# Move of the second-MLP bias and rectification in the node update from the row layout to the transposed layout

A Trainium2 kernel in raw Bass, reviewed for correctness before it was run.

## The reference

~~~python
import numpy as np
import jax
import jax.numpy as jnp
def _softmax(x, axis=-1):
    return jax.nn.softmax(x, axis=axis)
def _gelu(x):
    return jax.nn.gelu(x, approximate=True)
def _silu(x):
    return jax.nn.silu(x)
def _sigmoid(x):
    return jax.nn.sigmoid(x)
def _layernorm(x, axis=-1, eps=1e-05):
    m = jnp.mean(x, axis=axis, keepdims=True)
    v = jnp.var(x, axis=axis, keepdims=True)
    return (x - m) / jnp.sqrt(v + eps)
def _scatter_add(tgt, idx, src, axis=0):
    return tgt.at[idx].add(src)
def _segment_sum(src, seg, n):
    return jax.ops.segment_sum(src, seg, n)
kernel_name = 'mk_gnn_preln_d2_gnn_r8_92948c'
def setup_inputs(seed: int=0):
    np.random.seed(seed)
    _w = jnp.asarray
    def _rec_inputs():
        import jax
        import jax.numpy as jnp
        _gk = jax.random.key(seed)
        x = -0.0009044 + 1 * jax.random.normal(jax.random.fold_in(_gk, 1), (12500, 32), jnp.float32)
        src = jax.random.randint(jax.random.fold_in(_gk, 2), (400000,), 0, 12500, jnp.int32)
        dst = jnp.minimum((12500 * jax.random.uniform(jax.random.fold_in(_gk, 3), (400000,)) ** 2.0).astype(jnp.int32), 99999)
        _o = jnp.argsort(dst, stable=True)
        src = src[_o]
        dst = dst[_o]
        edge_attr_16 = 0.000196303 + 1.00016 * jax.random.normal(jax.random.fold_in(_gk, 12), (400000, 16), jnp.float32)
        edge_attr_32 = -9.77346e-05 + 0.999888 * jax.random.normal(jax.random.fold_in(_gk, 13), (400000, 32), jnp.float32)
        return (x, src, dst, edge_attr_16, edge_attr_32)
    x, src, dst, edge_attr_16, edge_attr_32 = _rec_inputs()
    def _L0_gnn_setup():
        import jax, jax.numpy as jnp
        import numpy as np
        N = 6250
        E = 200000
        DN = 32
        DE = 16
        DI = DN + DE
        DH = 2 * DI
        def _linear_params(key, fan_in, fan_out, dtype=jnp.float32):
            k1, k2 = jax.random.split(key)
            bound = 1.0 / np.sqrt(fan_in)
            w = jax.random.uniform(k1, (fan_in, fan_out), dtype, -bound, bound)
            b = jax.random.uniform(k2, (fan_out,), dtype, -bound, bound)
            return (w, b)
        key = jax.random.key(seed)
        ks = jax.random.split(key, 7)
        x = jax.random.normal(ks[0], (N, DN), dtype=jnp.float32)
        edge_index = jax.random.randint(ks[1], (2, E), 0, N, dtype=jnp.int64)
        edge_attr = jax.random.normal(ks[2], (E, DE), dtype=jnp.float32)
        w1a, b1a = _linear_params(ks[3], DI, DH)
        w1b, b1b = _linear_params(ks[4], DH, DH)
        w2a, b2a = _linear_params(ks[5], DN + DH, DI)
        w2b, b2b = _linear_params(ks[6], DI, DN)
        return {'x': x, 'edge_index': edge_index, 'edge_attr': edge_attr, 'w1a': w1a, 'b1a': b1a, 'w1b': w1b, 'b1b': b1b, 'w2a': w2a, 'b2a': b2a, 'w2b': w2b, 'b2b': b2b}
    _L0_gnn_all = _L0_gnn_setup()
    _L0_gnn_in = {k: v for k, v in _L0_gnn_all.items() if k in ('w1a', 'b1a', 'w1b', 'b1b', 'w2a', 'b2a', 'w2b', 'b2b')}
    del _L0_gnn_all
    def _L1_gnn_setup():
        import jax, jax.numpy as jnp
        import numpy as np
        N_NODES = 6250
        N_EDGES = 200000
        D_FEAT = 32
        key = jax.random.key(seed)
        k1, k2, k3, k4 = jax.random.split(key, 4)
        node_feat = jax.random.normal(k1, (N_NODES, D_FEAT), dtype=jnp.float32)
        edge_feat = jax.random.normal(k2, (N_EDGES, D_FEAT), dtype=jnp.float32)
        eps = jnp.zeros((1,), dtype=jnp.float32)
        src = jax.random.randint(k3, (N_EDGES,), 0, N_NODES, dtype=jnp.int64)
        dst = jax.random.randint(k4, (N_EDGES,), 0, N_NODES, dtype=jnp.int64)
        return {'node_feat': node_feat, 'edge_feat': edge_feat, 'eps': eps, 'src': src, 'dst': dst}
    _L1_gnn_all = _L1_gnn_setup()
    _L1_gnn_in = {k: v for k, v in _L1_gnn_all.items() if k in ('eps',)}
    del _L1_gnn_all
    return {'x': x, 'src': src, 'dst': dst, 'edge_attr_16': edge_attr_16, 'edge_attr_32': edge_attr_32, 'L0_gnn_w1a': _L0_gnn_in['w1a'], 'L0_gnn_b1a': _L0_gnn_in['b1a'], 'L0_gnn_w1b': _L0_gnn_in['w1b'], 'L0_gnn_b1b': _L0_gnn_in['b1b'], 'L0_gnn_w2a': _L0_gnn_in['w2a'], 'L0_gnn_b2a': _L0_gnn_in['b2a'], 'L0_gnn_w2b': _L0_gnn_in['w2b'], 'L0_gnn_b2b': _L0_gnn_in['b2b'], 'L1_gnn_eps': _L1_gnn_in['eps']}
def reference(x, src, dst, edge_attr_16, edge_attr_32, L0_gnn_w1a, L0_gnn_b1a, L0_gnn_w1b, L0_gnn_b1b, L0_gnn_w2a, L0_gnn_b2a, L0_gnn_w2b, L0_gnn_b2b, L1_gnn_eps):
    import jax
    import jax.numpy as jnp
    def _L0_gnn_ref(x, edge_index, edge_attr, w1a, b1a, w1b, b1b, w2a, b2a, w2b, b2b):
        import jax, jax.numpy as jnp
        import numpy as np
        N = 6250
        E = 200000
        DN = 32
        DE = 16
        DI = DN + DE
        DH = 2 * DI
        def _linear_params(key, fan_in, fan_out, dtype=jnp.float32):
            k1, k2 = jax.random.split(key)
            bound = 1.0 / np.sqrt(fan_in)
            w = jax.random.uniform(k1, (fan_in, fan_out), dtype, -bound, bound)
            b = jax.random.uniform(k2, (fan_out,), dtype, -bound, bound)
            return (w, b)
        row = edge_index[0]
        col = edge_index[1]
        h = jnp.concatenate([x[row], edge_attr], axis=1)
        h = jnp.maximum(h @ w1a + b1a, 0.0)
        h = h @ w1b + b1b
        s = jax.ops.segment_sum(h, col, num_segments=x.shape[0])
        cnt = jax.ops.segment_sum(jnp.ones((col.shape[0],), x.dtype), col, num_segments=x.shape[0])
        agg = s / jnp.maximum(cnt, 1.0)[:, None]
        h2 = jnp.concatenate([x, agg], axis=1)
        h2 = jnp.maximum(h2 @ w2a + b2a, 0.0)
        return h2 @ w2b + b2b
    def _L1_gnn_ref(node_feat, edge_feat, eps, src, dst):
        import jax, jax.numpy as jnp
        import numpy as np
        N_NODES = 6250
        N_EDGES = 200000
        D_FEAT = 32
        m = jax.nn.relu(node_feat[src] + edge_feat)
        neigh = jax.ops.segment_sum(m, dst, num_segments=node_feat.shape[0])
        return (1.0 + eps[0]) * node_feat + neigh
    edge_index = jnp.stack([src, dst])
    h = jnp.maximum(_layernorm(x, axis=-1), 0.0)
    x = x + _L0_gnn_ref(h, edge_index, edge_attr_16, L0_gnn_w1a, L0_gnn_b1a, L0_gnn_w1b, L0_gnn_b1b, L0_gnn_w2a, L0_gnn_b2a, L0_gnn_w2b, L0_gnn_b2b)
    h = jnp.maximum(_layernorm(x, axis=-1), 0.0)
    x = x + _L1_gnn_ref(h, edge_attr_32, L1_gnn_eps, src, dst)
    return x
_drawn_inputs = setup_inputs
def setup_inputs(seed=0):
    import zlib
    import numpy as np
    out = dict(_drawn_inputs(seed))
    spreads = {}
    factors = {'edge_attr_16': 8.0,
     'L0_gnn_w1a': 8.0,
     'L0_gnn_b1a': 33.149,
     'L0_gnn_w1b': 6.31,
     'L0_gnn_b1b': 51.679,
     'L0_gnn_b2a': 30.821,
     'L0_gnn_b2b': 7.765}
    for name, (base, spread) in spreads.items():
        noise = np.random.default_rng([zlib.crc32(name.encode()), seed]).standard_normal(out[name].shape)
        drawn = base * np.exp(spread * noise) if base else spread * noise
        out[name] = jnp.asarray(drawn.astype(out[name].dtype))
    for name, factor in factors.items():
        out[name] = (out[name] * factor).astype(out[name].dtype)
    return out
~~~

## The kernel before

This version passed the check below.

Parts that the change does not touch are left out, as marked.

~~~python
from collections import namedtuple
from contextlib import ExitStack
import concourse.bass as bass
from concourse import mybir
P = 128
WINDOW = 48
WINDOW_SHARE_BITS = 16
WINDOW_SHARE = -(-(1 << WINDOW_SHARE_BITS) // WINDOW)
TILES = 5
CHUNK = TILES * P
SLOTS = 5
ROW_PAD = SLOTS
PIECE = 14
PITCH = 16
PIECE_SHARE_BITS = 16
PIECE_SHARE = -(-(1 << PIECE_SHARE_BITS) // PIECE)
PICK_SLOTS = (0, 1, 2, 3, 4)
LN_EPS = 1e-5
F32 = mybir.dt.float32
F32R = mybir.dt.float32r
I32 = mybir.dt.int32
ALU = mybir.AluOpType
ACT = mybir.ActivationFunctionType
AX = mybir.AxisListType
Pick = namedtuple("Pick", "slot tile row place")
PICK_TABLE = (Pick(0, 4, 1, 0), Pick(1, 4, 2, 1), Pick(1, 3, 0, 5), Pick(2, 4, 3, 2), Pick(3, 4, 4, 3),
              Pick(3, 3, 5, 6), Pick(4, 4, 6, 4))
PICK_ROWS = len(PICK_TABLE)
LAYER_PICKS = ((tuple(pick for pick in PICK_TABLE if pick.tile == TILES - 1),) * 2,
               (PICK_TABLE, PICK_TABLE))
BATCH_SLOTS = ((0, 1), (2, 3), (4,))
BATCH_OF_SLOT = (0, 0, 1, 1, 2)
# ... lines 33 to 39 left out
def before(turn, even_count, odd_count):
    passed = even_count * ((turn.offset + 1) // 2) + odd_count * (turn.offset // 2)
    return (even_count + odd_count) * turn.half + passed
def spread(ap, count, axis):
    shape = list(ap.shape)
    shape.insert(axis, count)
# ... lines 46 to 51 left out
def gnn_kernel(nc, x, src_cols, src_picks, dst_cols, dst_rows, edge16, edge32, w1a, b1a, w1b_t, b1b,
               w2a, b2a, w2b, b2b, eps, out):
    N, D = x.shape
    EDGE_ROWS = edge16.shape[1]
    D_EDGE = EDGE_ROWS // TILES
    PICK_ROW = P - D
    CHUNKS = edge16.shape[0]
    H1 = b1a.shape[0]
    H2 = b2a.shape[0]
    NP = 125
    BLOCKS = N // NP
    ITERS = CHUNKS // SLOTS
    SUMS = H1 + 1
    H2C = H2 + 1
    R_PAD = 64
    PSUM_COLS = 512
    LN_BLOCKS = 20
    LN_STEPS = BLOCKS // LN_BLOCKS
    GROUP = P // D
    GROUPS = BLOCKS // GROUP
    STEP_GROUPS = LN_BLOCKS // GROUP
    ROW_SLOTS = 4
    BATCH = 4
    BATCHES = BLOCKS // BATCH
    PAIRS = BATCH // 2
    AHEAD = 3
    PIECES = BLOCKS // PIECE
    HIGH_BITS = 12
    SUMMANDS = 2 * D + 2
    OUT_PARTS = 5
    LATE_ENDS = (20, 40, 60, 80, 92, 100)
    PLACES = ITERS * PICK_ROWS
    SUM_COLS = max(N + 2 * WINDOW, P * BLOCKS)
    WIDES = 3
    LINED = 4
    SPLIT_ROWS = (slice(0, 112), slice(112, NP))
# ... lines 88 to 96 left out
    projected_rows = nc.dram_tensor("projected_rows", [N, H1], F32, kind="Internal").ap()
    hidden_rows = nc.dram_tensor("hidden_rows", [N, D], F32, kind="Internal").ap()
    base_rows = nc.dram_tensor("base_rows", [ITERS, ROW_PAD], I32, kind="Internal").ap()
    base_line = nc.dram_tensor("base_line", [ITERS, SLOTS], F32, kind="Internal").ap()
    owner_rows = nc.dram_tensor("owner_rows", [ITERS, PICK_ROWS, P], F32, kind="Internal").ap()
    assert ROW_PAD == SLOTS
    far_rows = nc.dram_tensor("far_rows", [ITERS, ROW_PAD], I32, kind="Internal").ap()
    with ExitStack() as ctx:
        def sb(name, shape, dt=F32, scope=None):
            return (scope or ctx).enter_context(nc.sbuf_tensor(name, shape, dt))
        def sem(name):
            return ctx.enter_context(nc.semaphore(name))
        nodes = sb("nodes", [P, BLOCKS, D])
        hidden = sb("hidden", [P, BLOCKS, D])
        part_high = sb("part_high", [P, BLOCKS * D], F32R)
        part_low = sb("part_low", [P, BLOCKS * D], F32R)
        stats = sb("stats", [P, 4, BLOCKS])
        sums = sb("sums", [P, SUM_COLS])
        w_edge = sb("w_edge", [P, TILES, H1])
        w1b_ext_t = sb("w1b_ext_t", [P, SUMS])
        w2a_low = sb("w2a_low", [P, H2])
        w_mean = sb("w_mean", [P, P])
        w_out = sb("w_out", [P, GROUP, D])
        bias_self = sb("bias_self", [P, H2])
        eps_col = sb("eps_col", [P, 1])
        one_eps = sb("one_eps", [P, 1])
        ln_eps = sb("ln_eps", [P, 1])
        zero_col = sb("zero_col", [P, 1])
        ident = sb("ident", [P, P])
        window_i = sb("window_i", [P, WINDOW], I32)
        window_f = sb("window_f", [P, WINDOW])
        piece_i = sb("piece_i", [P, PIECES], I32)
        minus_piece = sb("minus_piece", [P, PIECES])
        sources = sb("sources", [P, CHUNKS, TILES], I32)
        destinations = sb("destinations", [P, CHUNKS, TILES], I32)
        offsets = destinations[:, :, :].bitcast(F32)
# ... lines 133 to 158 left out
        owner_in = sb("owner_in", [P, PICK_ROWS, P])
        wide_rows = [sb(f"wide_rows{s}", [P, P]) for s in range(WIDES)]
        bank = [ctx.enter_context(nc.psum_tensor(f"bank{k}", [P, PSUM_COLS], F32)) for k in range(8)]
        gathers_in = [[sem(f"gather_in{layer}_{k}") for k in range(SLOTS)] for layer in range(2)]
        bounds_in = sem("bounds_in")
        rows_in = sem("rows_in")
        opened = sem("opened")
        ramps_ready = sem("ramps_ready")
        destinations_in = sem("destinations_in")
        mean_weights_in = sem("mean_weights_in")
        late_weights_in = sem("late_weights_in")
        N_MEAN_WEIGHTS = 3
        N_LATE_WEIGHTS = 6
        far_staged = sem("far_staged")
        far_edge_in = sem("far_edge_in")
        far_multiplied = sem("far_multiplied")
        far_added = sem("far_added")
        far_moved = sem("far_moved")
        far_hot = sem("far_hot")
        far_window = sem("far_window")
        owners_out = sem("owners_out")
        owners_in = [[sem("owners_in0")], [sem(f"owners_in1_{parity}") for parity in range(2)]]
        x_view = x.rearrange("(p b) f -> p b f", b=BLOCKS)
        out_view = out.rearrange("(p b) f -> p b f", b=BLOCKS)
        projected_view = projected_rows.rearrange("(p b) f -> p b f", b=BLOCKS)
        hidden_view = hidden_rows.rearrange("(p b) f -> p b f", b=BLOCKS)
        SCRATCH_EDGES = CHUNKS * TILES
        SCRATCH_ROWS = SCRATCH_EDGES + SLOTS * CHUNK
        SCRATCH = SCRATCH_ROWS + 5 * PLACES
# ... lines 188 to 196 left out
        FIRST_CODES = 4
# ... lines 198 to 200 left out
        ROWS_MOVED = 16 * len(SPLIT_ROWS)
# ... lines 202 to 215 left out
        def centre(dve, step, s, blocks_of=ln_blocks):
            b = blocks_of(step)
            mean, total = stats[0:NP, 0, b], stats[0:NP, 1, b]
            nc.vector.tensor_reduce(total, nodes[0:NP, b, :], AX.X, ALU.add).then_inc(s["totals"], 1)
            dve.wait_ge(s["totals"], step + 1)
            nc.vector.tensor_scalar(mean, total, 1.0 / D, None, ALU.mult).then_inc(s["averaged"], 1)
# ... lines 222 to 224 left out
        def add_squares(dve, squares, step, s, blocks_of=ln_blocks):
            dve.wait_ge(s["squared"], step + 1)
            b = blocks_of(step)
            nc.vector.tensor_reduce(stats[0:NP, 1, b], squares[0:NP, 0:b.stop - b.start, :], AX.X,
                                    ALU.add).then_inc(s["spreads"], 1)
        def scale(dve, step, s, blocks_of=ln_blocks):
            b = blocks_of(step)
# ... lines 232 to 294 left out
        def prepare(scope):
# ... lines 296 to 328 left out
            N_DIAGONALS = 2 * GROUP
            N_EDGE_WEIGHTS = TILES + 2
            LEAD = 2
            CODE_STEP = LN_STEPS - 2
            TURN_CODES_AFTER = GROUPS - 3
# ... lines 334 to 336 left out
            def moved(g):
                count = sum(by_scalar(h) == by_scalar(g) for h in range(g + 1))
                return (moved_by_scalar if by_scalar(g) else moved_by_vector), count
            def copy_projected(copy, on, g, done):
                on.wait_ge(products, g + 1)
                if g >= ROW_SLOTS:
# ... lines 343 to 345 left out
            with nc.Block() as block:
                @block.sync
                def _(sp):
# ... lines 349 to 359 left out
                    sp.dma_start(w1b_ext_t[0:H1, 0:H1], w1b_t).then_inc(mean_weights_in, 16)
                    sp.dma_start(w1b_ext_t[0:H1, H1:SUMS], b1b.unsqueeze(1)).then_inc(mean_weights_in, 16)
                    sp.dma_start(w2a_low[0:H1, :], w2a[D:D + H1, :]).then_inc(mean_weights_in, 16)
                    sp.dma_start(sources[:, :, :], src_cols).then_inc(sources_in, 16)
# ... lines 364 to 378 left out
                def _(act):
                    def copy_turned(g):
                        act.wait_ge(turned, g + 1)
                        if g >= 2:
                            act.wait_ge(self_products, g - 1)
                        nc.scalar.copy(hidden_t[:, g % 2, 0:NP], bank[g % 2][:, 0:NP]).then_inc(turned_copied, 1)
                    def copy_self(g):
                        act.wait_ge(self_products, g + 1)
# ... lines 387 to 429 left out
                def _(pool):
# ... lines 431 to 446 left out
                    pool.wait_ge(fills, 1 + WIDES)
                    nc.gpsimd.memset(w_mean[H1:SUMS, H2:H2C], 1.0).then_inc(tail_fills, 1)
                    pool.wait_ge(tail_fills, 1)
                    nc.gpsimd.memset(sums[:, SCRATCH:SUM_COLS], 0.0).then_inc(tail_fills, 1)
# ... lines 451 to 457 left out
                def _(pe):
                    pe.wait_ge(ident_ready, 1)
                    def turn(g):
                        pe.wait_ge(normed, g * GROUP // LN_BLOCKS + 1)
                        if g >= 2:
                            pe.wait_ge(turned_copied, g - 1)
                        nc.tensor.transpose(bank[g % 2][:, 0:NP],
                                            hidden[0:NP, g * GROUP:(g + 1) * GROUP, :].rearrange("p b f -> p (b f)"),
                                            ident[0:NP, 0:NP]).then_inc(turned, 1)
                    turn(0)
                    for g in range(GROUPS):
                        if g + 1 < GROUPS:
                            turn(g + 1)
                        if g == 0:
                            pe.wait_ge(diagonals_in, 16 * N_DIAGONALS)
                        pe.wait_ge(turned_copied, g + 1)
                        if g >= 2:
                            done, count = moved(g - 2)
# ... lines 476 to 495 left out
                def _(dve):
# ... lines 497 to 503 left out
                    def divide():
                        dve.wait_ge(division, 2)
                        nc.vector.tensor_scalar(whole, picked_source, 1.0 / BLOCKS, 0.5 / BLOCKS - 0.5, ALU.mult,
                                                ALU.add).then_inc(division, 1)
                        dve.wait_ge(division, 3)
                        nc.vector.scalar_tensor_tensor(out=rest, in0=whole, scalar=float(-BLOCKS), in1=picked_source,
                                                       op0=ALU.mult, op1=ALU.add).then_inc(division, 1)
                    def correct():
                        dve.wait_ge(division, 4)
                        nc.vector.tensor_scalar(carry, rest, float(BLOCKS), None, ALU.is_ge).then_inc(division, 1)
                        dve.wait_ge(division, 5)
                        nc.vector.scalar_tensor_tensor(out=block_of, in0=carry, scalar=float(-BLOCKS), in1=rest,
                                                       op0=ALU.mult, op1=ALU.add).then_inc(division, 1)
                    def encode():
                        dve.wait_ge(division, 6)
                        nc.vector.tensor_tensor(rest, whole, carry, ALU.add).then_inc(division, 1)
                        nc.vector.tensor_scalar(picked_source, block_of, float(PIECE_SHARE), None, ALU.mult
                                                ).then_inc(division, 1)
# ... lines 522 to 525 left out
                        nc.vector.tensor_single_scalar(picked_source, picked_source, float(PIECES - 1), ALU.min
                                                       ).then_inc(division, 1)
                        dve.wait_ge(division, 10)
                        nc.vector.scalar_tensor_tensor(out=whole.bitcast(F32), in0=rest, scalar=float(PIECES),
                                                       in1=picked_source, op0=ALU.mult, op1=ALU.add
                                                       ).then_inc(codes_ready, 1)
                    def place():
                        nc.vector.scalar_tensor_tensor(out=places[:, :, :].rearrange("p i r -> p (i r)"),
                                                       in0=picked_source, scalar=float(-PIECE), in1=block_of,
                                                       op0=ALU.mult, op1=ALU.add).then_inc(places_ready, 1)
                    nc.vector.memset(ln_eps[:, :], LN_EPS).then_inc(ln_eps_ready, 1)
                    nc.vector.memset(zero_col[:, :], 0.0)
                    nc.vector.memset(edges[64:PICK_ROW, :, 0:P], 1.0)
                    dve.wait_ge(counted, 2)
                    nc.vector.tensor_copy(window_f[:, :], window_i[:, :])
                    nc.vector.tensor_scalar(minus_piece[:, :], piece_i[:, :], -1.0, None, ALU.mult)
                    for step in range(LEAD):
                        dve.wait_ge(x_in[step], ROWS_MOVED)
                        centre(dve, step, norm)
                    for step in range(LEAD):
                        add_squares(dve, squares[step % 2], step, norm)
                        scale(dve, step, norm)
                    for step in range(LN_STEPS):
                        ahead = step + LEAD
                        for n, g in enumerate(groups_of(step)):
# ... lines 551 to 575 left out
        def sum_near_windows(layer, scope):
# ... lines 577 to 588 left out
            PICKS = [len(some) for some in picks]
            ROUND = sum(PICKS)
            NBATCHES = len(BATCH_SLOTS)
# ... lines 592 to 652 left out
            if layer == 0:
                LOOK, SELECT = 3, 3
# ... lines 655 to 657 left out
            else:
                LOOK, SELECT = 2, 1
                pick_home = [0, 1, 2, 5, 6, 0, 1, 2, 5, 6, 0, 1, 2, 5]
                ROW_BANK = 7
# ... lines 662 to 673 left out
            GEN_STEP = (0, 1, 3) if layer == 0 else (0, 2, 4)
# ... lines 675 to 702 left out
            def lined_rows(q):
                flat = messages[:, :, :].rearrange("p t n -> p (t n)")
                first = q % LINED * BATCH * NP
                return flat[:, first:first + BATCH * NP].rearrange("p (b n) -> p b n", n=NP)
            def line_up(copy, engine, q, done):
                if q >= LINED:
                    engine.wait_ge(turned, q - LINED + 1)
                copy(lined_rows(q), sums[:, 0:N].rearrange("f (p b) -> f b p", b=BLOCKS)[
                    :, q * BATCH:(q + 1) * BATCH, :]).then_inc(done, 1)
            FIRST, BEFORE_LAST, LAST = Turn(0, 0), Turn(0, ITERS - 2), Turn(0, ITERS - 1)
            HALVES = (ITERS - 1) // 2
            with nc.Block(no_gpsimd_drain=True) as block:
                @block.sync
                def _(sp):
                    def exchange_bounds():
# ... lines 718 to 724 left out
                        sp.dma_start(bases[:, :], base_rows.rearrange("i s -> (i s)").unsqueeze(0)
                                     ).then_inc(bounds_in, 16)
                        sp.dma_start(fars[:, :], far_rows.rearrange("i s -> (i s)").unsqueeze(0)
                                     ).then_inc(bounds_in, 16)
                    if layer == 0:
# ... lines 730 to 732 left out
                        sp.dma_start(edges[:, slots_of(0), :],
                                     edge32[0:SLOTS, :, :, :].rearrange("k p t d -> p k (t d)")).then_inc(edge_in, 16)
                    if layer == 0:
                        sp.wait_ge(owners_out, ROWS_MOVED)
                        load_owners(0, owner_in, owners_in[0][0])
                    else:
                        sp.wait_ge(hidden_read, 1)
                        load_owners(1, owners_of(Turn(0, 1)), owners_in[1][1])
                    if layer == 0:
                        sp.dma_start(destinations[:, :, :], dst_cols).then_inc(destinations_in, 16)
                        exchange_bounds()
                        sp.dma_start(eps_col[:, :], eps.partition_broadcast(P)).then_inc(late_weights_in, 16)
                        sp.dma_start(bias_self[:, :], b2a.partition_broadcast(P)).then_inc(late_weights_in, 16)
                        for j in range(2):
                            sp.dma_start(w_out[j * R_PAD:j * R_PAD + H2, j, :], w2b).then_inc(late_weights_in, 16)
                            sp.dma_start(w_out[j * R_PAD + H2:j * R_PAD + H2C, j, :],
                                         b2b.unsqueeze(0)).then_inc(late_weights_in, 16)
                    if layer == 0:
                        with sp.Fori(0, ITERS - 1) as i:
                            sp.wait_ge(squares_up, NBATCHES * i + NBATCHES)
                            load_owners(i + 1, owner_in, owners_in[0][0])
                    else:
                        def load_second_next(turn):
                            i = number(turn)
                            sp.wait_ge(squares_up, NBATCHES * i + NBATCHES)
                            load_owners(i + 2, owners_of(turn), owners_in[1][odd(turn)])
                        with sp.Fori(0, HALVES - 1) as half:
# ... lines 760 to 762 left out
                    if layer:
                        for part in range(OUT_PARTS):
                            sp.wait_ge(joined, (part + 1) * BATCHES // OUT_PARTS)
                            move_rows(sp, lambda rows: out_view[rows, out_blocks(part), :],
                                      lambda rows: nodes[rows, out_blocks(part), :], stored)
# ... lines 768 to 892 left out
                def _(act):
# ... lines 894 to 910 left out
                    def copy_pick(n, turn):
                        slot = picks[odd(turn)][n].slot
                        act.wait_ge(picks_turned, picks_before(turn) + (n + ROUND + 1))
                        nc.scalar.copy(edge_t(slot, odd(turn))[PICK_ROW:P, :], bank[7][PICK_ROW:P, 0:P]
                                       ).then_inc(picks_copied, 1)
                    def rectify(k, turn):
                        if layer:
                            act.wait_ge(rows_split, chunks_before(turn) + (k + 1))
                            nc.scalar.activation(message_parts[:, k, :, 0:2 * D], message[k][:, :, 0:2 * D],
                                                 ACT.Relu).then_inc(rectified, 1)
                        else:
                            act.wait_ge(added, chunks_before(turn) + (k + SLOTS + 1))
# ... lines 923 to 925 left out
                            nc.scalar.activation(message[k][:, 0:tiles, 0:row], gathered_rows(k, row)[:, 0:tiles, :],
                                                 ACT.Relu).then_inc(rectified, 1)
                    def load_edges(turn):
                        i, slots = number(turn), slots_of(odd(turn))
# ... lines 930 to 978 left out
                def _(dve):
# ... lines 980 to 999 left out
                                                       WINDOW_SHARE_BITS, ALU.arith_shift_right
                                                       ).then_inc(bounds_ready, 1)
                    def find_offsets():
                        dve.wait_ge(bounds_in, 48)
                        dve.wait_ge(destinations_in, 16)
                        nc.vector.tensor_tensor(offsets, destinations[:, :, :],
                                                spread(base_all[:, :], TILES, 2), ALU.subtract).then_inc(offset_ready, 1)
                        dve.wait_ge(offset_ready, 1)
                    def finish_preparation():
                        nc.vector.tensor_reduce(far_max[:, :], fars[:, :], AX.X, ALU.max).then_inc(farthest, 1)
                        dve.wait_ge(late_weights_in, 16 * N_LATE_WEIGHTS)
                        nc.vector.tensor_scalar(one_eps[:, :], eps_col[:, :], 1.0, None, ALU.add)
                        nc.vector.tensor_tensor(self_part[0:NP, :, :], self_part[0:NP, :, :],
                                                spread(bias_self[0:NP, :], BLOCKS, 1), ALU.add)
                        dve.wait_ge(farthest, 1)
                        nc.vector.tensor_copy(far_flag[:, :], far_max[:, :])
                    def select(n, turn, early=False):
                        pick, place = picks[odd(turn)][n], place_in_round(n, turn)
                        placed = placed_rows[placed_home[place]]
                        done = picks_before(turn)
                        dve.wait_ge(pieces_summed, done + (n + ROUND + 1))
                        if early:
                            dve.wait_ge(picked, done + (n + ROUND + 1 - since(placed_home, place)))
                        if n == 0:
                            dve.wait_ge(laid_out, 2 * number(turn) + 2)
                        nc.vector.scalar_tensor_tensor(
                            out=placed[:, :, :], in0=spread(window_f[:, 0:PITCH], D, 1),
                            scalar=places_now[:, odd(turn), pick.place:pick.place + 1],
                            in1=bank[pick_home[place]][:, 0:PITCH * D].rearrange("p (f b) -> p f b", f=D),
# ... lines 1029 to 1032 left out
                        else:
                            rows = gathered_rows(pick.slot, row)[:, pick.tile, :]
                        nc.vector.tensor_reduce(rows, placed[:, :, :], AX.X, ALU.add).then_inc(picked, 1)
                    def mark(k, turn):
                        nc.vector.tensor_tensor(
                            onehot[k][:, :, :], spread(ramp[window_home(k, turn)], TILES, 1),
                            spread(offsets_now[:, odd(turn), k, :], WINDOW, 2), ALU.is_equal).then_inc(hot, 1)
                    def add_edges(k, turn):
                        counts = [16 * tiles_in(k, parity) for parity in range(2)]
# ... lines 1042 to 1053 left out
                        total = rows if layer == 0 else row_sums(k, turn)
                        nc.vector.tensor_tensor(total, rows, other, ALU.add).then_inc(added, 1)
                    def split_rows(k, turn):
                        rows = row_sums(k, turn)
# ... lines 1058 to 1069 left out
                    def add_window(k, turn, base):
                        dve.wait_ge(windows, chunks_before(turn) + (k + SLOTS + 1))
                        dve.wait_ge(summed, chunks_before(turn) + (k + SLOTS))
                        nc.vector.tensor_tensor(sums[0:width, bass.ds(base, WINDOW)],
                                                sums[0:width, bass.ds(base, WINDOW)],
                                                bank[window_home(k, turn)][0:width, 0:WINDOW],
                                                ALU.add).then_inc(summed, 1)
                    def lay_out(turn):
                        i, parity = number(turn), odd(turn)
# ... lines 1079 to 1115 left out
                    else:
                        nc.vector.scalar_tensor_tensor(out=nodes[0:NP, :, :], in0=hidden[0:NP, :, :],
                                                       scalar=one_eps[0:NP, 0:1], in1=nodes[0:NP, :, :],
                                                       op0=ALU.mult, op1=ALU.add).then_inc(hidden_read, 1)
                        nc.vector.memset(message_parts[:, :, :, 2 * D:SUMMANDS].bitcast(F32), 0.0)
                    if layer == 0:
# ... lines 1122 to 1143 left out
                    def join(q, half, done):
                        b = slice(q * BATCH, (q + 1) * BATCH)
                        turned_rows = bank[q % len(bank)][0:NP, 0:BATCH * P].rearrange("p (b n) -> p b n", n=P)
                        nc.vector.tensor_tensor(nodes[0:NP, b, :], nodes[0:NP, b, :],
                                                turned_rows[:, :, half * D:(half + 1) * D], ALU.add).then_inc(done, 1)
                    if layer:
                        for q in range(BATCHES + 1):
# ... lines 1151 to 1156 left out
        def sum_far_windows(layer):
# ... lines 1158 to 1168 left out
            def chunk_messages(i, k):
                chunk = SLOTS * i + k
                with nc.Block() as block:
# ... lines 1172 to 1201 left out
                    def _(dve):
# ... lines 1203 to 1211 left out
                        nc.vector.tensor_tensor(gathered_rows(0, row), gathered_rows(0, row), other,
                                                ALU.add).then_inc(added, 1)
                clear(staged, edge_in, multiplied, added)
            def add_window(base, w):
                with nc.Block() as block:
                    @block.vector
                    def _(dve):
                        nc.vector.tensor_scalar(far_offset[:, :], far_offset[:, :], float(-WINDOW), None,
                                                ALU.add).then_inc(moved, 1)
                        dve.wait_ge(moved, 1)
                        nc.vector.tensor_tensor(far_onehot, spread(window_f[:, :], TILES, 1),
                                                spread(far_offset[:, :], WINDOW, 2), ALU.is_equal).then_inc(hot, 1)
                        dve.wait_ge(window, 1)
                        first = nc.s_assert_within(base + w * WINDOW, 0, N - 1 + WINDOW)
# ... lines 1226 to 1253 left out
        def update_nodes(scope):
            inverse = sb("inverse", [P, 2, BATCH], scope=scope)
            update = sb("update", [P, AHEAD, BATCH, R_PAD], scope=scope)
            update_t = sb("update_t", [P, 2, PAIRS, P], scope=scope)
            lined_sums = sb("lined_sums", [P, LINED, BATCH, NP], scope=scope)
            flat_messages = messages[:, :, :].rearrange("p t n -> p (t n)")
            squares = borrowed_steps(flat_messages, 2)
            norm = norm_semaphores(1)
            padded = sem("padded")
            normed = norm["normed"]
            means = sem("means")
            lined = sem("lined")
            capped = sem("capped")
            inverted = sem("inverted_counts")
            scaled = sem("scaled")
            shifted = sem("shifted")
            updates = sem("updates")
            turned = sem("turned1")
            turned_copied = sem("turned_copied1")
            outputs = sem("outputs")
            advanced = sem("advanced")
            hidden_out = sem("hidden_out")
            LATE_STEPS = len(LATE_ENDS)
            last_batch = [end // BATCH - 1 for end in LATE_ENDS]
            parts = split_semaphores(1)
            masked = [borrowed_steps(flat_messages, s) for s in range(2)]
            SPLIT_AFTER = 6
            split_last = [step for step in range(LATE_STEPS) if last_batch[step] + SPLIT_AFTER >= BATCHES]
            def masked_late(step):
                b = late_blocks(step)
# ... lines 1284 to 1286 left out
            TURN, OUTPUT = AHEAD, AHEAD + 2
            def blocks(q):
                return slice(q * BATCH, (q + 1) * BATCH)
            with nc.Block(no_gpsimd_drain=True) as block:
                @block.tensor
                def _(pe):
                    def mean(q):
                        if q >= AHEAD:
                            pe.wait_ge(scaled, q - AHEAD + 1)
                        pe.wait_ge(lined, q + 1)
                        for j in range(BATCH):
                            last = nc.tensor.matmul(bank[q % AHEAD][0:NP, j * P:(j + 1) * P],
                                                    lined_sums[0:SUMS, q % LINED, j, :], w_mean[0:SUMS, :],
                                                    start=True, stop=True)
                        last.then_inc(means, 1)
                    def turn(q):
                        pe.wait_ge(updates, q + 1)
                        if q == 0:
                            pe.wait_ge(padded, 2)
                        if q >= 2:
                            pe.wait_ge(turned_copied, q - 1)
                        for j in range(PAIRS):
                            last = nc.tensor.transpose(
                                bank[TURN + q % 2][:, j * NP:(j + 1) * NP],
                                update[0:NP, q % AHEAD, 2 * j:2 * j + 2, :].rearrange("p b f -> p (b f)"),
                                ident[0:NP, 0:NP])
                        last.then_inc(turned, 1)
                    for q in range(AHEAD):
                        mean(q)
                    turn(0)
                    for q in range(BATCHES):
                        if q + 1 < BATCHES:
                            turn(q + 1)
                        pe.wait_ge(turned_copied, q + 1)
                        if q >= 2:
                            pe.wait_ge(advanced, q - 1)
                        for j in range(PAIRS):
                            last = nc.tensor.matmul(bank[OUTPUT + q % 2][0:NP, j * P:(j + 1) * P],
                                                    update_t[:, q % 2, j, 0:NP],
                                                    w_out[:, :, :].rearrange("p j n -> p (j n)"),
                                                    start=True, stop=True)
                        last.then_inc(outputs, 1)
                        if q + AHEAD < BATCHES:
                            mean(q + AHEAD)
                @block.scalar
                def _(act):
                    def rectify(q):
                        act.wait_ge(shifted, q + 1)
                        nc.scalar.activation(update[0:NP, q % AHEAD, :, 0:H2], update[0:NP, q % AHEAD, :, 0:H2],
                                             ACT.Relu).then_inc(updates, 1)
                    def clear_sums(q):
                        act.wait_ge(lined, q + 1)
                        nc.scalar.copy(sums[0:2 * D, 0:N].rearrange("f (p b) -> f p b", b=BLOCKS)[:, :, blocks(q)],
                                       spread(zero_col[0:2 * D, 0:1].broadcast_to([2 * D, NP]), BATCH, 2))
                    def keep_late_high(step):
                        act.wait_ge(parts["masked"], step + 1)
                        copy_high(late_blocks(step), masked_late(step), parts)
                    nc.scalar.copy(sums[0:2 * D, N:SUM_COLS],
                                   zero_col[0:2 * D, 0:1].broadcast_to([2 * D, SUM_COLS - N]))
                    rectify(0)
                    for q in range(BATCHES):
                        if q + 1 < BATCHES:
                            rectify(q + 1)
                        act.wait_ge(turned, q + 1)
                        if q >= 2:
                            act.wait_ge(outputs, q - 1)
                        nc.scalar.copy(update_t[:, q % 2, :, 0:NP],
                                       bank[TURN + q % 2][:, 0:PAIRS * NP].rearrange("p (j n) -> p j n", n=NP)
                                       ).then_inc(turned_copied, 1)
                        clear_sums(q)
                        for step in range(LATE_STEPS):
                            if q == last_batch[step] + 2:
                                square(act, squares, step, norm, late_blocks)
                                root(act, step, norm, late_blocks)
                            if q == last_batch[step] + SPLIT_AFTER:
                                keep_late_high(step)
                    square(act, squares, LATE_STEPS - 1, norm, late_blocks)
                    root(act, LATE_STEPS - 1, norm, late_blocks)
                    for step in split_last:
                        keep_late_high(step)
                @block.vector
                def _(dve):
                    def first_layer(q):
                        s = q % AHEAD
                        dve.wait_ge(means, q + 1)
                        view = bank[s][0:NP, 0:BATCH * P].rearrange("p (b n) -> p b n", n=P)
                        count = view[:, :, H2:H2C].rearrange("p b o -> p (b o)")
                        nc.vector.tensor_scalar(inverse[0:NP, 0, :], count, 1.0, None, ALU.max).then_inc(capped, 1)
                        dve.wait_ge(capped, q + 1)
                        nc.vector.reciprocal(inverse[0:NP, 1, :], inverse[0:NP, 0, :]).then_inc(inverted, 1)
                        dve.wait_ge(inverted, q + 1)
                        if q >= AHEAD:
                            dve.wait_ge(turned, q - AHEAD + 1)
                        nc.vector.tensor_tensor(update[0:NP, s, :, 0:H2], view[:, :, 0:H2],
                                                spread(inverse[0:NP, 1, :], H2, 2), ALU.mult).then_inc(scaled, 1)
                        dve.wait_ge(scaled, q + 1)
                        nc.vector.tensor_tensor(update[0:NP, s, :, 0:H2], update[0:NP, s, :, 0:H2],
                                                self_part[0:NP, blocks(q), :], ALU.add).then_inc(shifted, 1)
                    def mask_late_high(step):
                        dve.wait_ge(normed, step + 1)
# ... lines 1387 to 1396 left out
                    for q in range(BATCHES):
# ... lines 1398 to 1401 left out
                        nc.vector.tensor_tensor(by_pair, by_pair,
                                                bank[OUTPUT + q % 2][0:NP, 0:PAIRS * P].rearrange(
                                                    "p (j c) -> p j c", c=P)[:, :, 0:2 * D], ALU.add).then_inc(advanced, 1)
                        for step in range(LATE_STEPS):
                            if q == last_batch[step] + 2:
# ... lines 1407 to 1429 left out
                def _(pool):
                    nc.gpsimd.memset(update[:, :, :, H2:H2C], 1.0).then_inc(padded, 1)
                    nc.gpsimd.memset(update[:, :, :, H2C:R_PAD], 0.0).then_inc(padded, 1)
                    def subtract_late_high(step):
                        pool.wait_ge(parts["masked"], step + 1)
# ... lines 1435 to 1460 left out
def kernel(**inputs):
# ... lines 1462 to 1481 left out
    args = [nc.dram_tensor(f"in_{k}", v.shape, _mybir.dt.from_np(v.dtype), kind="ExternalInput").ap()
            for k, v in arrays.items()]
    out = nc.dram_tensor("out_0", a["x"].shape, F32, kind="ExternalOutput").ap()
# ... lines 1485 to 1488 left out
~~~

## The change

The node update added `b2a` to every row of `self_part` ahead of time, and ScalarE rectified each batch in place before TensorE transposed it. After the transpose the features lie on partitions, so the bias can be a per-partition scalar. The copy out of PSUM therefore becomes one `ACT.Relu` activation with `bias=bias_col[:, 0:1]`. This removes a full-width VectorE add over `self_part`, one ScalarE pass per batch and the `updates` semaphore hop between VectorE and TensorE.

~~~diff
--- before.py
+++ after.py
@@ -116,9 +116,9 @@
         w1b_ext_t = sb("w1b_ext_t", [P, SUMS])
         w2a_low = sb("w2a_low", [P, H2])
         w_mean = sb("w_mean", [P, P])
         w_out = sb("w_out", [P, GROUP, D])
-        bias_self = sb("bias_self", [P, H2])
+        bias_col = sb("bias_col", [P, 1])
         eps_col = sb("eps_col", [P, 1])
         one_eps = sb("one_eps", [P, 1])
         ln_eps = sb("ln_eps", [P, 1])
         zero_col = sb("zero_col", [P, 1])
@@ -167,9 +167,9 @@
         destinations_in = sem("destinations_in")
         mean_weights_in = sem("mean_weights_in")
         late_weights_in = sem("late_weights_in")
         N_MEAN_WEIGHTS = 3
-        N_LATE_WEIGHTS = 6
+        N_LATE_WEIGHTS = 7
         far_staged = sem("far_staged")
         far_edge_in = sem("far_edge_in")
         far_multiplied = sem("far_multiplied")
         far_added = sem("far_added")
@@ -534,8 +534,9 @@
                                                        in0=picked_source, scalar=float(-PIECE), in1=block_of,
                                                        op0=ALU.mult, op1=ALU.add).then_inc(places_ready, 1)
                     nc.vector.memset(ln_eps[:, :], LN_EPS).then_inc(ln_eps_ready, 1)
                     nc.vector.memset(zero_col[:, :], 0.0)
+                    nc.vector.memset(bias_col[:, :], 0.0)
                     nc.vector.memset(edges[64:PICK_ROW, :, 0:P], 1.0)
                     dve.wait_ge(counted, 2)
                     nc.vector.tensor_copy(window_f[:, :], window_i[:, :])
                     nc.vector.tensor_scalar(minus_piece[:, :], piece_i[:, :], -1.0, None, ALU.mult)
@@ -741,10 +742,11 @@
                     if layer == 0:
                         sp.dma_start(destinations[:, :, :], dst_cols).then_inc(destinations_in, 16)
                         exchange_bounds()
                         sp.dma_start(eps_col[:, :], eps.partition_broadcast(P)).then_inc(late_weights_in, 16)
-                        sp.dma_start(bias_self[:, :], b2a.partition_broadcast(P)).then_inc(late_weights_in, 16)
                         for j in range(2):
+                            sp.dma_start(bias_col[j * R_PAD:j * R_PAD + H2, :], b2a.unsqueeze(1)
+                                         ).then_inc(late_weights_in, 16)
                             sp.dma_start(w_out[j * R_PAD:j * R_PAD + H2, j, :], w2b).then_inc(late_weights_in, 16)
                             sp.dma_start(w_out[j * R_PAD + H2:j * R_PAD + H2C, j, :],
                                          b2b.unsqueeze(0)).then_inc(late_weights_in, 16)
                     if layer == 0:
@@ -1008,10 +1010,8 @@
                     def finish_preparation():
                         nc.vector.tensor_reduce(far_max[:, :], fars[:, :], AX.X, ALU.max).then_inc(farthest, 1)
                         dve.wait_ge(late_weights_in, 16 * N_LATE_WEIGHTS)
                         nc.vector.tensor_scalar(one_eps[:, :], eps_col[:, :], 1.0, None, ALU.add)
-                        nc.vector.tensor_tensor(self_part[0:NP, :, :], self_part[0:NP, :, :],
-                                                spread(bias_self[0:NP, :], BLOCKS, 1), ALU.add)
                         dve.wait_ge(farthest, 1)
                         nc.vector.tensor_copy(far_flag[:, :], far_max[:, :])
                     def select(n, turn, early=False):
                         pick, place = picks[odd(turn)][n], place_in_round(n, turn)
@@ -1266,9 +1266,8 @@
             capped = sem("capped")
             inverted = sem("inverted_counts")
             scaled = sem("scaled")
             shifted = sem("shifted")
-            updates = sem("updates")
             turned = sem("turned1")
             turned_copied = sem("turned_copied1")
             outputs = sem("outputs")
             advanced = sem("advanced")
@@ -1299,9 +1298,9 @@
                                                     lined_sums[0:SUMS, q % LINED, j, :], w_mean[0:SUMS, :],
                                                     start=True, stop=True)
                         last.then_inc(means, 1)
                     def turn(q):
-                        pe.wait_ge(updates, q + 1)
+                        pe.wait_ge(shifted, q + 1)
                         if q == 0:
                             pe.wait_ge(padded, 2)
                         if q >= 2:
                             pe.wait_ge(turned_copied, q - 1)
@@ -1329,12 +1328,8 @@
                         if q + AHEAD < BATCHES:
                             mean(q + AHEAD)
                 @block.scalar
                 def _(act):
-                    def rectify(q):
-                        act.wait_ge(shifted, q + 1)
-                        nc.scalar.activation(update[0:NP, q % AHEAD, :, 0:H2], update[0:NP, q % AHEAD, :, 0:H2],
-                                             ACT.Relu).then_inc(updates, 1)
                     def clear_sums(q):
                         act.wait_ge(lined, q + 1)
                         nc.scalar.copy(sums[0:2 * D, 0:N].rearrange("f (p b) -> f p b", b=BLOCKS)[:, :, blocks(q)],
                                        spread(zero_col[0:2 * D, 0:1].broadcast_to([2 * D, NP]), BATCH, 2))
@@ -1342,18 +1337,15 @@
                         act.wait_ge(parts["masked"], step + 1)
                         copy_high(late_blocks(step), masked_late(step), parts)
                     nc.scalar.copy(sums[0:2 * D, N:SUM_COLS],
                                    zero_col[0:2 * D, 0:1].broadcast_to([2 * D, SUM_COLS - N]))
-                    rectify(0)
                     for q in range(BATCHES):
-                        if q + 1 < BATCHES:
-                            rectify(q + 1)
                         act.wait_ge(turned, q + 1)
                         if q >= 2:
                             act.wait_ge(outputs, q - 1)
-                        nc.scalar.copy(update_t[:, q % 2, :, 0:NP],
-                                       bank[TURN + q % 2][:, 0:PAIRS * NP].rearrange("p (j n) -> p j n", n=NP)
-                                       ).then_inc(turned_copied, 1)
+                        nc.scalar.activation(update_t[:, q % 2, :, 0:NP],
+                                             bank[TURN + q % 2][:, 0:PAIRS * NP].rearrange("p (j n) -> p j n", n=NP),
+                                             ACT.Relu, bias=bias_col[:, 0:1]).then_inc(turned_copied, 1)
                         clear_sums(q)
                         for step in range(LATE_STEPS):
                             if q == last_batch[step] + 2:
                                 square(act, squares, step, norm, late_blocks)
~~~

## The check

The check is the build for the chip, then a run in the instruction-level simulator with its race detector on. The run must end, and the outputs must be finite and agree with the reference within bounds. The ways it can end:

A. it passes
B. a data race: two accesses to the same memory (SBUF, PSUM or DRAM) that nothing orders, a PSUM bank conflict among them
C. a semaphore race: a wait that different increments can meet, or an increment or clear that is not ordered with a wait and can change what the wait sees
D. deadlock or hang: instructions wait on each other for ever, whether the build finds the cycle, the simulator stops, or the run times out
E. NaN or inf turns up in an output or on the way
F. wrong values: finite, but they differ from the reference by more than the check allows
G. a read of memory that was never written or still holds another tile's data, or an access out of bounds
H. the build refuses the kernel: no space, an operand or instruction that the hardware rules do not allow, or a check of the builder such as low-precision accumulation
I. the chip stops the program with an error

## The review, before the run

**Layout of the bias.** The transpose takes `update[0:NP, q % AHEAD, 2 * j:2 * j + 2, :]` as `(b f)` with `R_PAD = 64`. Partition `b*64 + f` therefore holds feature f. With H2 = 48, the DMAs fill `bias_col` on partitions 0–47 and 64–111, which are the rows that `w_out` uses for `w2b`. Partitions 48 and 112 carry the ones that multiply `b2b`. There the bias is 0 and Relu(1) = 1. Partitions 49–63 and 113–127 stay 0. Both pairs of a batch share this layout, so one column serves `[128, 2, 125]`.

**Initialisation.** `nc.vector.memset(bias_col[:, :], 0.0)` covers all 128 partitions, so the activation reads no unwritten byte.

**memset against DMA on `bias_col`.** The memset is in the Block of `prepare`, and the DMAs are issued in the later Block of `sum_near_windows(0)`. The end of the first Block orders them. `zero_col` is already read across the same boundary, with a memset that has no increment.

**DMA against the ScalarE read.** VectorE waits on `late_weights_in` in `finish_preparation`. ScalarE reads in the later Block of `update_nodes`. `w_out` reaches TensorE by the same route.

**Count on `late_weights_in`.** There is one DMA for `eps_col`, and three in each of two trips (`bias_col`, `w2b`, `b2b`). That makes 1 + 6 = 7, which matches `N_LATE_WEIGHTS = 7`. The only visible wait is for the full 112, so no partial count can satisfy it.

**`update` buffer.** VectorE writes `scaled`, waits for it, then writes `shifted`. TensorE now waits `pe.wait_ge(shifted, q + 1)`, and `padded` at q = 0. Slot reuse at q + 3 waits for `turned` to reach q + 1, after the transposes that read the slot. ScalarE no longer touches the buffer, so the direct hop is complete.

**`update_t` and the turn banks.** `outputs >= q - 1` still guards the `update_t` half, and `turned_copied` is still incremented once per batch. Banks 3 and 4 are rewritten only after `turned_copied` reaches q - 1. Mean banks 0–2 and output banks 5–6 are unchanged.

**Lost transitive order.** This is the place that deserves the least trust. In trip q ScalarE used to observe `shifted` at q + 2. It now observes q + 1, through `turned`. Other ScalarE work could have leaned on the earlier knowledge: `square`, `root`, `keep_late_high` and `clear_sums`.
- `clear_sums` has its own `lined` wait, and `keep_late_high` waits on `parts["masked"]`.
- The late squares run at q = 6, 11, 16, 21, 24 and after the loop. Reuse of `squares` at q = 11 needs the reduction from about VectorE trip 6. `turned >= 12` implies `shifted >= 12`, which should be far later.
- At q = 24 and after the loop, both versions have seen `shifted = 25`, so the tightest steps lose nothing.

**Deadlock.** `turn(q + 1)` needs `shifted >= q + 2`. The old path needed that same value plus a ScalarE step, so the dependency graph only loses edges. When ScalarE blocks in `square` or `root`, it has already issued the copy for that q, as before. `outputs` can reach q + 1 and let VectorE continue.

**Shapes and rules.** `b2a.unsqueeze(1)` is [48, 1], the same form as the `b1b.unsqueeze(1)` load. The Trainium skill's page "ScalarE: Activation LUTs" allows a [128, 1] pointer bias, applied before the function, so the result is Relu(x + b). The SBUF footprint shrinks.

**Numerics.** Only the order of the fp32 additions changes: (agg + self) + bias instead of agg + (self + bias). In the visible code `self_part` has no other reader that needs the bias.

**Remaining risk.** A use of `updates` or `bias_self` in the omitted lines would stop the build. An omitted ScalarE wait that leaned on `rectify` would be a race.

A 92%, B 3%, C 1%, D 1%, E 0.5%, F 1%, G 0.5%, H 1%, I 0%
Forecast: A

## The result

The version passed the check. It also gave the right result on a Trainium2 chip.

## Why

The check passed, and the chip also gave the right result. No run with a part left out is shown, so the reasons below come from reading the code.

**The bias meets the right feature.** `update` has `R_PAD = 64` columns per block. The transpose reads two blocks as `"p b f -> p (b f)"`, so feature f of block b arrives on partition 64b + f. The load `bias_col[j * R_PAD:j * R_PAD + H2, :]` fills partitions 0–47 and 64–111. Loading only one half would have left every second block without its bias, which gives finite but wrong values.

**The constant lane survives.** The old ScalarE pass rectified only columns `0:H2`. The new one covers all 128 partitions, including 48 and 112, which carry the ones that multiply `b2b`. Those lanes compute Relu(1 + 0) = 1, and the padding lanes compute Relu(0) = 0. Both results need the new `nc.vector.memset(bias_col[:, :], 0.0)`. Without it, 32 partitions of the bias operand would never have been written, and the simulator fills such memory with NaN.

**The memset comes before the loads.** VectorE runs the memset in the Block of `prepare`, with no increment of its own. The loads are issued by the sync engine in the later Block of `sum_near_windows`. `zero_col` is also set by a memset with no increment and read by ScalarE in a later Block. The race detector reported nothing on either.

**The loads come before the read.** The semaphore `late_weights_in` receives one increment of 16 for `eps_col` and three in each of two trips, 7 × 16 = 112 in all. The wait is `dve.wait_ge(late_weights_in, 16 * N_LATE_WEIGHTS)` with the constant raised to 7. Left at 6, the wait for 96 could have been met before all seven DMAs had landed, so a load might still be in flight. ScalarE reads the column in the Block of `update_nodes`, after the Block that holds this wait.

**TensorE waits for the last writer of `update`.** VectorE writes the product (`scaled`), waits on it, adds `self_part` and increments `shifted`. The transpose now waits `pe.wait_ge(shifted, q + 1)`. A wait on `scaled` would have let it read while the addition was still in progress. A wait left on `updates` would have had no producer once `rectify` was gone.

**Reuse of buffers is guarded as before.** Slot `q % AHEAD` of `update` is rewritten only after `dve.wait_ge(turned, q - AHEAD + 1)`. The activation still increments `turned_copied` once per batch. That count lets the output matmul read `update_t` and lets `turn` rewrite a bank two batches later. `act.wait_ge(outputs, q - 1)` still protects the half of `update_t` being overwritten.

**ScalarE knows less, but enough.** At trip q it used to have seen `shifted` at q + 2. It now learns q + 1, through `turned`. The visible remaining work that came after a `rectify` has its own waits: `lined` in `clear_sums` and `parts["masked"]` in `keep_late_high`. For `square` and `root`, the race detector reported nothing, so the lost margin appears not to have been needed. The waits inside them cannot be read from the printed code.

**Numerics.** The sum changes from agg + (self + bias) to (agg + self) + bias. This stayed within the bounds. By how much it moved the output is not shown.

## On a chip

This version was run on a Trainium2 chip and was right there, so for these inputs nothing is left open about the values. In general, an activation on a chip needs its function in the active table set. The Trainium skill's "ScalarE: Activation LUTs" says that a missing function gives wrong values without a fault, that the compiler back end normally prevents this by placing the table loads, and that relu, like copy, is in every set.

## The review in hindsight

The forecast was right. The deciding step was working out the partition map: "Partition `b*64 + f` therefore holds feature f", followed by the check that lanes 48 and 112 give "Relu(1) = 1". The count "1 + 6 = 7" and the trace of `shifted` against slot reuse closed two other ways in which this change could have failed.

One step was weaker than the rest. For reuse of `squares`, the review wrote that `shifted >= 12` "should be far later" than the needed reduction. That is an estimate of where the reduction stands in VectorE's omitted lines, not an ordering line that can be quoted. The printed helper shows that `add_squares` increments `s["spreads"]` after reading the buffer, and the review could have named that as an increment on which a ScalarE wait would settle the question. Any such wait is in lines left out, so the doubt could not be fully closed by reading.

## What to carry to other kernels

When a per-feature bias moves across a transpose, work out which partition each feature lands on, padding and constant lanes included, and check that the bias operand is written on every partition that the instruction reads. When a load is added to a counted semaphore, recount all its increments against the wait. When an engine's pass is removed, find the new last writer for each reader, and list what that engine's removed waits had also been ordering.
